# A change to a kernel

A Trainium2 kernel in raw Bass. Each change is traced through the code before it is run; then its result is given, and at the end why.

## The inputs

The reference program's inputs, by name, type and shape:

~~~text
x: float32 [16, 56, 128]
ctx_768: float32 [16, 1500, 96]
L0_xattn_w_qkv: float32 [128, 384]
L0_xattn_b_qkv: float32 [384]
L0_xattn_w_so: float32 [128, 128]
L0_xattn_b_so: float32 [128]
L0_xattn_w_q: float32 [128, 128]
L0_xattn_b_q: float32 [128]
L0_xattn_w_k: float32 [96, 128]
L0_xattn_b_k: float32 [128]
L0_xattn_w_v: float32 [96, 128]
L0_xattn_b_v: float32 [128]
L0_xattn_w_co: float32 [128, 128]
L0_xattn_b_co: float32 [128]
L0_xattn_w1: float32 [128, 512]
L0_xattn_b1: float32 [512]
L0_xattn_w2: float32 [512, 512]
L0_xattn_b2: float32 [512]
L0_xattn_w3: float32 [512, 128]
L0_xattn_b3: float32 [128]
L0_xattn_ln_g: float32 [128]
L0_xattn_ln_b: float32 [128]
L1_xattn_Wq: float32 [128, 1024]
L1_xattn_Wk: float32 [96, 1024]
L1_xattn_Wv: float32 [96, 1024]
L1_xattn_Wo: float32 [1024, 128]
L1_xattn_bo: float32 [128]
L1_xattn_gamma: float32 [128]
L1_xattn_beta: float32 [128]
~~~

## The kernel

This version passes the check below. Parts that the changes do not touch are left out, as marked.

~~~python
from contextlib import ExitStack
import itertools
import numpy as np
import concourse.bass as bass
from concourse import mybir
from concourse.alu_op_type import AluOpType as ALU
ACT = mybir.ActivationFunctionType
AX = mybir.AxisListType
F32 = mybir.dt.float32
F16 = mybir.dt.float16
BF16 = mybir.dt.bfloat16
B, SQ, D = 16, 56, 128
# ... lines 13 to 17 left out
TOK = B * SQ
TP = 2 * SQ
NT = B // 2
HALF = TOK // 2
NQ = H * SQ
KC = 125
NC = SK // KC
KP = 128
SP = 500
# ... lines 27 to 32 left out
QT = NQ // 128
MR = 2 * QT
# ... lines 35 to 39 left out
def shape_table():
# ... lines 41 to 44 left out
    t[:, C_MM:C_M16] = (r >= 96) * (r < 96 + MR) * ((r - 96) % QT == np.arange(QT))
# ... lines 46 to 49 left out
def wait_for(eng, sem, count):
    if isinstance(count, int) and count <= 0:
        return
    eng.wait_ge(sem, count)
def spread(ap, dim, n):
    shape = list(ap.shape)
    return ap.unsqueeze(dim).broadcast_to(shape[:dim] + [n] + shape[dim:])
def over_pairs(eng, body, before=(), last=1):
    for i, par in before:
        body(i, par)
    for par in (0, 1):
# ... lines 61 to 67 left out
def inside(i, par, ahead):
    return not isinstance(i, int) or 0 <= 2 * i + par + ahead < B
def program(nc, table, x, ctx_768, w_qkv, b_qkv, w_so, b_so, w_q, b_q, w_k, b_k, w_v, b_v, w_co, b_co,
            w1, b1, w2, b2, w3, b3, ln_g, ln_b, Wq, Wk, Wv, Wo, bo, gamma, beta, out):
    with ExitStack() as ctx:
# ... lines 73 to 78 left out
        PS = ctx.enter_context(nc.psum_tensor("PS", [128, 8, 512], F32))
        tab = sb("tab", [128, C_END])
        ident = tab[:, C_ID:C_M4]
# ... lines 82 to 111 left out
        cx = sb_in(cross, "cx", [KC, 2, NC, DC])
# ... lines 113 to 115 left out
        Kst = sb_in(cross, "Kst", [96 + MR, 2, G, SK], F16)
        Vst = sb_in(cross, "Vst", [KC, 2, NC, PAIRS, 32])
        m_part = sb_in(cross, "m_part", [128, QT, NSP])
        mtop = sb_in(cross, "mtop", [128, QT])
        mhigh = sb_in(cross, "mhigh", [128, QT], F16)
        mneg = sb_in(cross, "mneg", [128, MR])
        Os = sb_in(cross, "Os", [128, 5 * SQ])
        rs = sb_in(cross, "rs", [SQ, 4, 4])
        an = sb_in(cross, "an", [TURN, 2, 4, 2, DH0])
        x_steps = sem("x_steps")
        cx_in = [sem("cx_in0"), sem("cx_in1")]
        k_out, kst_in = sem("k_out"), [sem(f"kst_in{part}") for part in range(NSP)]
        c_halves = nc.dram_tensor("c_halves", (B, 2, DC, NC * KP), F16, kind="Internal").ap()
        k_halves = nc.dram_tensor("k_halves", (2, D, 2, SK), F16, kind="Internal").ap()
        ct_ones, v_zero, ones_set, zeros_set = sem("ct_ones"), sem("v_zero"), sem("ones_set"), sem("zeros_set")
        ct_turned, ct_kept, ct_split, c_out = sem("ct_turned"), sem("ct_kept"), sem("ct_split"), sem("c_out")
        cx_high, cx_low, cx_blank, ct_in = sem("cx_high"), sem("cx_low"), sem("cx_blank"), sem("ct_in")
        k_made, k_high, k_split = sem("k_made"), sem("k_high"), sem("k_split")
        v_made, v_kept, q_laid, qmx_laid = sem("v_made"), sem("v_kept"), sem("q_laid"), sem("qmx_laid")
        s_filled, s_reduced = sem("s_filled"), sem("s_reduced")
        m_link, m_ready, m_turned, m_laid = sem("m_link"), sem("m_ready"), sem("m_turned"), sem("m_laid")
# ... lines 137 to 144 stand in the diff
        EARLY = 4
# ... lines 146 to 152 stand in the diff
        wqkv = sb_in(first, "wqkv", [D, 3 * D])
        bqk = sb_in(first, "bqk", [D, 2])
        SQT = sb_in(first, "SQT", [D, B, SQ])
        SKT = sb_in(first, "SKT", [D, B, SQ])
        selfa = ExitStack()
        Kbd = sb_in(selfa, "Kbd", [D, 2, 2, H // 2, SQ])
        Qp = sb_in(selfa, "Qp", [D, 2, 2, 64])
        Xd = sb_in(selfa, "Xd", [D, 2, 2, 2, SQ])
        V2 = sb_in(selfa, "V2", [TP, 2, 2, D])
        Vbd = sb_in(selfa, "Vbd", [TP, 2, 2, PAIRS, 18])
        top = sb_in(selfa, "top", [128, 2, H])
        Sm = sb_in(selfa, "Sm", [128, 2, NQ])
        Pe = sb_in(selfa, "Pe", [128, 2, NQ])
        PT = sb_in(selfa, "PT", [TP, PAIRS, 128])
        rsum = sb_in(selfa, "rsum", [128, PAIRS, 2])
        ao = sb_in(selfa, "ao", [128, PAIRS, 2, DH0])
        s_ones, s_biased = sem("s_ones"), sem("s_biased")
        s_staged, s_kbd, s_vbd = sem("s_staged"), sem("s_kbd"), sem("s_vbd")
        s_v, s_vkept, s_scores = sem("s_v"), sem("s_vkept"), sem("s_scores")
# ... lines 172 to 187 stand in the diff
            return not isinstance(n, int) or n >= 2
        def context_there(eng, n):
            if turned_by_dma(n):
                eng.wait_ge(ct_in, (n - 1) * 32)
            else:
# ... lines 193 to 199 stand in the diff
            slot, n = (par + ahead) % 2, i * 2 + par + ahead
            pool.wait_ge(cx_high, n - 1)
            nc.gpsimd.tensor_tensor(cxl[0:KC, :, 0:DC], cx[:, slot], cxh[0:KC, :, 0:DC], ALU.subtract).then_inc(cx_low, 1)
        def turn_rows(sp, i, par, ahead):
# ... lines 204 to 220 stand in the diff
            sp.dma_start(k_halves[slot], KH[:, slot]).then_inc(k_out, 16)
            sp.wait_ge(k_out, n * 16 + 16)
            lay(0)
# ... lines 224 to 240 stand in the diff
        def k_piece(pe, i, par, k, mode=LOOP):
            n = i * 2 + par + 2
            if mode == OPEN:
                pe.wait_ge(ct_split, n * 3 + k + 1)
# ... lines 245 to 254 stand in the diff
            pe.matmul(o, wkv16[:, 0, 1, :], high, start=False, stop=False)
            pe.matmul(o, wkv16[0:DC, 0, 0, :], low, start=False, stop=True).then_inc(k_made, 1)
        def value_bank(k, early):
            return (V_BANK, 4, 5)[k] if early else V_BANK
        def v_piece(pe, i, par, k, early=False):
            n, slot = i * 2 + par + 1, (par + 1) % 2
            if k == 0:
                context_there(pe, n)
                if not early:
                    pe.wait_ge(k_split, n * 3 + 3)
            elif not early:
                pe.wait_ge(v_kept, n * 3 + k)
            for c in range(4):
                high, low = cHi[0:DC + 1, slot, 4 * k + c, 0:KC], cLo[0:DC, slot, 4 * k + c, 0:KC]
                o = PS[0:KC, value_bank(k, early), c * D:(c + 1) * D]
                pe.matmul(o, high, wkv16[:, 1, 0, :], start=True, stop=False)
                pe.matmul(o, high, wkv16[:, 1, 1, :], start=False, stop=False)
                mm = pe.matmul(o, low, wkv16[0:DC, 1, 0, :], start=False, stop=True)
            mm.then_inc(v_made, 1)
        def keep_values(act, i, par, k, early=False):
            n, slot = i * 2 + par + 1, (par + 1) % 2
            act.wait_ge(v_made, n * 3 + k + 1)
# ... lines 277 to 279 left out
        def keep_context(act, i, par, k, mode):
            n, bank = i * 2 + par + 2, work_bank(None, k, mode)
            act.wait_ge(ct_turned, n * 3 + k + 1)
            if k == 0:
                wait_for(act, c_out, (n - 1) * 32)
            nc.scalar.copy(cHi[0:DC, par, 4 * k:4 * k + 4, 0:KC], PS[0:DC, bank, 0:SP].rearrange("p (c k) -> p c k", c=4)).then_inc(ct_kept, 1)
        def split_context(dve, i, par, k, mode):
            n, bank = i * 2 + par + 2, work_bank(None, k, mode)
            dve.wait_ge(ct_kept, n * 3 + k + 1)
            nc.vector.tensor_tensor(cLo[0:DC, par, 4 * k:4 * k + 4, 0:KC], PS[0:DC, bank, 0:SP].rearrange("p (c k) -> p c k", c=4),
                                    cHi[0:DC, par, 4 * k:4 * k + 4, 0:KC], ALU.subtract).then_inc(ct_split, 1)
        def keep_keys(act, i, par, k, mode=LOOP):
            n, bank = i * 2 + par + 2, work_bank(K_BANK, k, mode)
            act.wait_ge(k_made, n * 3 + k + 1)
            if k == 0:
                wait_for(act, k_out, (n - 1) * 16)
            nc.scalar.activation(KH[:, par, 0, k * SP:(k + 1) * SP], PS[:, bank, 0:SP], ACT.Identity, scale=1 / WS).then_inc(k_high, 1)
        def split_keys(dve, i, par, k, mode=LOOP):
            n, bank = i * 2 + par + 2, work_bank(K_BANK, k, mode)
            dve.wait_ge(k_high, n * 3 + k + 1)
            nc.vector.scalar_tensor_tensor(out=KH[:, par, 1, k * SP:(k + 1) * SP], in0=PS[:, bank, 0:SP], scalar=1 / WS,
                                           in1=KH[:, par, 0, k * SP:(k + 1) * SP], op0=ALU.mult, op1=ALU.subtract).then_inc(k_split, 1)
        def lay_queries(pool, i, par):
            nc.gpsimd.tensor_tensor(Qmx[:, par].rearrange("p (h q) -> p h q", h=H),
                                    Qall[:].rearrange("p (b q) -> p b q", b=B)[:, bass.ds(i * 2 + par + 2, 1), :].broadcast_to([D, H, SQ]),
                                    spread(tab[:, C_M16:C_MV], 2, SQ), ALU.mult).then_inc(qmx_laid, 1)
        def lay_own_keys(t, slot, j):
            nc.gpsimd.tensor_tensor(Kbd[:, slot, j], SKT[:, bass.ds(t * 2 + j, 1), :].broadcast_to([D, H // 2, SQ]),
                                    spread(tab[:, C_M8:C_END], 2, SQ), ALU.mult).then_inc(s_kbd, 1)
# ... lines 309 to 313 left out
        with nc.Block() as block:
            @block.sync
            def _(sp):
# ... lines 317 to 320 left out
                load_context(sp, -1, 0, 2)
# ... lines 322 to 325 left out
                load_context(sp, -1, 0, 3)
            @block.gpsimd
            def _(pool):
# ... lines 329 to 332 left out
                nc.gpsimd.memset(Kst[96:96 + MR].bitcast(F32), TWO_ONES).then_inc(ones_set, 1)
# ... lines 334 to 338 left out
            def _(pe):
                pe.wait_ge(table_in, 16)
                pe.wait_ge(x_in, 16)
                for t in range(NT):
                    mm = pe.transpose(PS[:, t // 4, (t % 4) * TP:(t % 4 + 1) * TP], X[:, t, :], ident[0:TP, 0:TP])
# ... lines 344 to 346 left out
                for half in range(2):
# ... lines 348 to 351 left out
                    if half == 0:
                        for k in range(NSP):
                            turn_context(pe, -1, 0, k, mode=OPEN)
            @block.vector
            def _(dve):
# ... lines 357 to 365 left out
                for slot in range(2):
                    for j in range(2):
                        nc.vector.tensor_copy(Vbd[:, slot, j, :, 16:18], spread(tab[0:TP, C_MV:C_M8], 1, PAIRS)).then_inc(s_ones, 1)
                dve.wait_ge(bqk_in, 16)
                for half in range(2):
                    for at, (s, rows_of) in enumerate(((1, SKT), (0, SQT))):
                        dve.wait_ge(qk_made, 2 * half + at + 1)
                        nc.vector.tensor_scalar(rows_of[:, half * (B // 2):(half + 1) * (B // 2)].rearrange("p b q -> p (b q)"), PS[:, 2 * s + half, 0:HALF],
                                                bqk[:, s:s + 1], None, ALU.add).then_inc(qk_kept, 1)
                    if half == 0:
                        for k in range(NSP):
                            split_context(dve, -1, 0, k, mode=OPEN)
# ... lines 378 to 381 left out
            def _(act):
                act.wait_ge(wkv_in, 64)
                nc.scalar.activation(wkv16[:, :, 0, :], wkv[:], ACT.Identity, scale=WS).then_inc(wkv_high, 1)
                for k in range(NSP):
                    keep_context(act, -1, 0, k, mode=OPEN)
        LATER = 19
        def row(k):
            return spread(rows[:, k, :], 1, NT)
# ... lines 390 to 397 left out
        def there(t, ahead):
            return not isinstance(t, int) or 0 <= t + ahead < NT
        with nc.Block() as block:
            @block.sync
            def _(sp):
                store_context(sp, -1, 0, 2)
                lay_keys(sp, -1, 0, 2)
# ... lines 405 to 419 left out
            def _(pool):
                def step(t, slot):
                    if there(t, 0) and not (isinstance(t, int) and t == 0):
# ... lines 423 to 425 left out
                    if there(t, -1):
                        pool.wait_ge(s_vkept, t)
                        wait_for(pool, s_pv, t - 2)
                        for j in range(2):
                            v = nc.gpsimd.tensor_tensor(
                                Vbd[:, 1 - slot, j, :, 0:16].rearrange("p a (b c) -> p a b c", b=2),
                                V2[:, 1 - slot, j].rearrange("p (a b c) -> p a b c", a=PAIRS, b=2),
                                spread(spread(tab[0:TP, C_MV:C_M8], 1, PAIRS), 3, DH0), ALU.mult)
# ... lines 434 to 438 left out
            def _(act):
                def stage(t, slot):
                    nc.scalar.copy(Qp[:, slot, :, 0:SQ], SQT[:, bass.ds(t * 2, 2), :]).then_inc(s_staged, 1)
                    nc.scalar.copy(Xd[:, slot], spread(T128[:].rearrange("p (b q) -> p b q", b=B)[:, bass.ds(t * 2, 2), :], 2, 2)).then_inc(s_staged, 1)
                def step(t, slot):
                    if there(t, -2):
                        act.wait_ge(s_aoT, t - 1)
                        nc.scalar.copy(att[:].rearrange("p (b q) -> p b q", b=B)[:, bass.ds(t * 2 - 4, 2), :],
# ... lines 447 to 455 left out
                    if isinstance(t, int) and t == 0:
                        for k in range(NSP):
                            keep_keys(act, -1, 0, k, mode=OPEN)
# ... lines 459 to 464 left out
            def _(pe):
# ... lines 466 to 473 left out
                def first_keys():
                    pe.wait_ge(wkv_split, 1)
                    pe.wait_ge(ct_ones, 3)
                    for k in range(NSP):
                        k_piece(pe, -1, 0, k, mode=OPEN)
                def step(t, slot):
                    other = 1 - slot
                    if there(t, 0):
                        for j in range(2):
                            for half in range(2):
                                rows_of = slice(64 * half, 64 * half + 64)
# ... lines 485 to 487 left out
                    if isinstance(t, int) and t == 0:
                        first_keys()
                    if isinstance(t, int) and t == 1:
                        pe.wait_ge(k_split, NSP)
                    if there(t, -2):
                        pe.wait_ge(s_ao, t - 1)
                        pe.transpose(PS[:, SB, 256:384], ao[:].rearrange("p a b c -> p (a b c)"), ident).then_inc(s_aoT, 1)
                    if there(t, -1):
                        pe.wait_ge(s_exp, t)
                        wait_for(pe, s_pt, t * 2 - 2)
                        for p in range(PAIRS):
                            mm = pe.transpose(PS[0:TP, 4 + p // 4, (p % 4) * 128:(p % 4 + 1) * 128],
                                              Pe[:, other, p * TP:(p + 1) * TP], ident)
# ... lines 501 to 517 left out
            def _(dve):
                def step(t, slot):
                    if there(t, 0):
                        dve.wait_ge(s_v, t + 1)
                        if isinstance(t, int) and t == 0:
                            dve.wait_ge(bv_in, 16)
                        wait_for(dve, s_vbd, t - 1)
                        nc.vector.tensor_tensor(V2[:, slot], PS[0:TP, 7, 0:2 * D].rearrange("p (j d) -> p j d", j=2),
                                                spread(rows[:, R_BV, :], 1, 2), ALU.add).then_inc(s_vkept, 1)
# ... lines 527 to 531 left out
                        nc.vector.tensor_tensor(Sm[:, slot].rearrange("p (a h k) -> p a h k", a=2, h=8), sc,
                                                spread(top[:, slot].rearrange("p (a h) -> p a h", a=2), 3, SQ),
                                                ALU.subtract).then_inc(s_sm, 1)
                    if isinstance(t, int) and t == 0:
                        for k in range(NSP):
                            split_keys(dve, -1, 0, k, mode=OPEN)
                    if there(t, -1):
# ... lines 539 to 543 left out
                        nc.vector.tensor_tensor(ao[:], o[:, :, 0:16].rearrange("p a (b c) -> p a b c", b=2),
                                                spread(rsum[:], 3, DH0), ALU.mult).then_inc(s_ao, 1)
# ... lines 546 to 549 left out
        Qst = sb_in(beyond, "Qst", [96 + MR, 2, G, GH * SQ], F16)
        Qmx = sb_in(beyond, "Qmx", [D, 2, NQ], F16)
        Pb = sb_in(beyond, "Pb", [KC, NPB, NQ])
        cxh = sb_in(beyond, "cxh", [128, NC, KP], F16)
# ... lines 554 to 559 left out
        def turn_normed(pe, tile_ready, done, base=0):
            for t in range(NT):
                pe.wait_ge(tile_ready, base + t + 1)
                mm = pe.transpose(PS[:, t // 4, (t % 4) * TP:(t % 4 + 1) * TP], normed[:, t, :], ident[0:TP, 0:TP])
# ... lines 564 to 569 left out
        def add_and_sum(dve, link, tag, made):
            for half in range(2):
                dve.wait_ge(made, half + 1)
                tiles = range(4 * half, 4 * half + 4)
                at = slice(tiles[0], tiles[-1] + 1)
# ... lines 575 to 612 left out
        with nc.Block() as block:
# ... lines 614 to 623 left out
            def _(pe):
# ... lines 625 to 634 left out
                for k in range(NSP):
                    turn_context(pe, -1, 1, k, mode=BESIDE_Q)
            @block.vector
            def _(dve):
# ... lines 639 to 645 left out
                for k in range(NSP):
                    split_context(dve, -1, 1, k, mode=BESIDE_Q)
            @block.scalar
            def _(act):
                norm_root(act, a_var, a_root)
                for k in range(NSP):
                    keep_values(act, -1, 1, k, early=True)
                keep_turned_act(act, a_turned, a_kept_act, 0)
                act.wait_ge(a_all, 1)
                nc.scalar.activation(Qall[:].rearrange("p (h c) -> p h c", h=2), PS[:, 6:8, 0:HALF], ACT.Identity, bias=bq[:, 0:1]).then_inc(a_high, 1)
                for k in range(NSP):
                    keep_context(act, -1, 1, k, mode=BESIDE_Q)
        with nc.Block() as block:
            @block.sync
            def _(sp):
                for block_row in range(2):
                    for g in range(G):
# ... lines 663 to 674 stand in the diff
            def _(pool):
                def body(i, par):
                    b = i * 2 + par
                    if inside(i, par, 1):
                        slot, n = (par + 1) % 2, b + 1
                        wait_for(pool, st_done, b * NC * 2)
                        if isinstance(i, int) and i < 0:
                            pool.wait_ge(q_in, 16 * 3 * G)
                        wait_for(pool, m_laid, b + 1)
                        for g in range(G):
                            q = nc.gpsimd.tensor_tensor(
                                Qst[0:96, slot, g].rearrange("p (j q) -> p j q", j=GH),
                                Q16[:, g, :].rearrange("p (b q) -> p b q", b=B)[:, bass.ds(n, 1), :].broadcast_to([96, GH, SQ]),
                                spread(tab[0:96, C_M4:C_MM], 2, SQ), ALU.mult)
                        q.then_inc(q_laid, 1)
# ... lines 690 to 697 stand in the diff
            def _(pe):
                def scores_t(i, par, c):
                    n = i * 2 + par
                    if c == 0:
                        for part in range(NSP):
                            pe.wait_ge(kst_in[part], n * 48 + 48)
                        pe.wait_ge(q_laid, n + 1)
                        pe.wait_ge(m_laid, n + 1)
                    for half in range(2):
                        u = 2 * c + half
                        wait_for(pe, exp_done, n * 2 * NC + u - 2)
                        for g in (2 * half, 2 * half + 1):
                            mm = pe.matmul(PS[0:KC, u % 3, (g % 2) * 224:(g % 2 + 1) * 224],
                                           Kst[:, par, g, c * KC:(c + 1) * KC], Qst[:, par, g, :], start=True, stop=True)
                        mm.then_inc(st_done, 1)
                def values(i, par, c):
                    n = i * 2 + par
                    pe.wait_ge(exp_done, (n * NC + c) * 2 + 2)
                    if c == 0:
                        pe.wait_ge(v_kept, n * 3 + 3)
                        wait_for(pe, o_kept, n)
                    for p in range(PAIRS):
                        mm = pe.matmul(PS[32 * (p % 4):32 * (p % 4) + 32, OB, (p // 4) * TP:(p // 4 + 1) * TP],
                                       Vst[:, par, c, p, :], Pb[:, c % NPB, p * TP:(p + 1) * TP],
                                       start=(c == 0 and p < 4), stop=(c == NC - 1), skip_group_check=True)
                    mm.then_inc(pv_done, 1)
# ... lines 724 to 731 stand in the diff
                        pe.wait_ge(k_high, n * 3 + part + 1)
# ... lines 733 to 742 stand in the diff
                def turn_attention(n):
                    pe.wait_ge(an_ready, n + 1)
                    pe.transpose(PS[:, WB, 0:TURN], an[:].rearrange("p a b c d -> p (a b c d)"), ident[0:TURN, 0:TURN]).then_inc(an_turned, 1)
# ... lines 746 to 752 stand in the diff
                    at_start = not has_b
                    for c in range(NC + LAG0):
                        pieces = [(k, 1) for k in (BESIDE_START if at_start else BESIDE)[c]] if has_1 else []
                        pieces += [(k, 2) for k in BESIDE_NEXT[c]] if has_2 else []
                        if has_b and c < NC:
                            scores_t(i, par, c)
                        if has_1 and c == 11:
                            turn_maximum(i, par)
                        for k, ahead in pieces[:1]:
                            score_piece(i, par, k, ahead)
# ... lines 763 to 772 stand in the diff
                            turn_attention(b - 1)
# ... lines 774 to 780 stand in the diff
                def keep_output(n):
                    act.wait_ge(pv_done, n * NC + NC)
                    nc.scalar.copy(Os[:, 0:4 * SQ], PS[:, OB, 0:4 * SQ]).then_inc(o_kept, 1)
                def keep_attention(n):
                    act.wait_ge(an_turned, n + 1)
                    nc.scalar.copy(att[:].rearrange("p (b q) -> p b q", b=B)[:, bass.ds(n, 1), :],
                                   PS[:, WB, 0:SQ].unsqueeze(1)).then_inc(att_kept, 1)
                def body(i, par):
                    b = i * 2 + par
                    has_b, has_1, has_2, has_old = inside(i, par, 0), inside(i, par, 1), inside(i, par, 2), inside(i, par, -1)
                    at_start = not has_b
                    if has_b and has_old:
                        keep_output(b - 1)
                    for c in range(NC + LAG0):
                        for half in range(2) if has_b and c < NC else ():
                            u = 2 * c + half
                            act.wait_ge(st_done, b * 2 * NC + u + 1)
                            if half == 0:
# ... lines 799 to 808 stand in the diff
                            keep_values(act, i, par, V_AT[c])
                over_pairs(act, body, before=((-1, 1),), last=2)
                keep_output(B - 1)
                keep_attention(B - 1)
            @block.vector
            def _(dve):
                def reduce_piece(i, par, k, ahead):
                    n = i * 2 + par + ahead
                    dve.wait_ge(s_filled, n * NPC + k + 1)
                    if k == 0:
                        wait_for(dve, m_link, n * 2)
                    t, part = PIECES[k]
                    nc.vector.tensor_reduce(m_part[:, t, part:part + 1], PS[:, 6 + k % 2, 0:SP], AX.X, ALU.max).then_inc(s_reduced, 1)
                def normalise(n):
                    dve.wait_ge(o_turned, n + 1)
                    w = PS[0:SQ, WB, :].rearrange("p (k t c) -> p k t c", k=4, t=4)
                    nc.vector.reciprocal(rs[:].unsqueeze(3), w[:, :, :, 16:17]).then_inc(r_ready, 1)
                    dve.wait_ge(r_ready, n + 1)
                    wait_for(dve, an_turned, n)
                    for j in range(2):
                        a = nc.vector.tensor_tensor(an[0:SQ, :, :, j, :], w[:, j::2, :, j * DH0:(j + 1) * DH0],
                                                    spread(rs[:, j::2, :], 3, DH0), ALU.mult)
                    a.then_inc(an_ready, 1)
                def highest(n):
                    dve.wait_ge(s_reduced, n * NPC + NPC)
                    nc.vector.tensor_reduce(mtop[:], m_part[:], AX.X, ALU.max).then_inc(m_link, 1)
                    dve.wait_ge(m_link, n * 2 + 1)
                    nc.vector.tensor_copy(mhigh[:], mtop[:]).then_inc(m_link, 1)
                    dve.wait_ge(m_link, n * 2 + 2)
                    wait_for(dve, m_turned, n)
                    nc.vector.tensor_scalar(mneg[:, 0:QT], mhigh[:], -1.0, None, ALU.mult)
                    nc.vector.tensor_tensor(mneg[:, QT:], mhigh[:], mtop[:], ALU.subtract).then_inc(m_ready, 1)
# ... lines 841 to 847 stand in the diff
                    has_b, has_1, has_2, has_old = inside(i, par, 0), inside(i, par, 1), inside(i, par, 2), inside(i, par, -1)
                    at_start = not has_b
                    for c in range(NC + LAG0):
                        pieces = [(k, 1) for k in (BESIDE_START if at_start else BESIDE)[c]] if has_1 else []
# ... lines 852 to 859 stand in the diff
                            reduce_piece(i, par, k, ahead)
                        if has_1 and c == 10:
                            highest(b + 1)
                        if has_1 and c == 11:
                            lay_highest(b + 1, (par + 1) % 2)
                over_pairs(dve, body, before=((-1, 1),))
                normalise(B - 1)
        beyond.close()
        cross.close()
        late = ExitStack()
        QK = late.enter_context(nc.sbuf_tensor("QK", [DC, 2, B, H, SQ], F16))
        d_cx = sb_in(late, "d_cx", [KC, 2, NC, DC])
        cNh = sb_in(late, "cNh", [KC, 2, NC, DC + 1], F16)
        cTh = sb_in(late, "cTh", [DC + MR, 2, NC, KP], F16)
        cTl = sb_in(late, "cTl", [DC, 2, NC, KP], F16)
        Qh = sb_in(late, "Qh", [DC + MR, 2, NQ], F16)
        Ql = sb_in(late, "Ql", [DC, 2, NQ], F16)
        m21 = sb_in(late, "m21", [128, QT, NSP])
# ... lines 878 to 881 left out
        PIECES1 = [(t, part) for part in range(NSP) for t in range(QT)]
        def load_halves(sp, i, par, half, queries_made=None, ahead=False):
            slot, n = (par + 1) % 2, i * 2 + par + 1
            keys, queries = ((cTh, Qh), (cTl, Ql))[half]
            if half == 0 and not ahead:
# ... lines 887 to 889 left out
            if queries_made is not None:
                sp.wait_ge(queries_made, H)
            sp.dma_start(queries[0:DC, slot].rearrange("p (h q) -> p h q", h=H).unsqueeze(1), QK[:, half, at]).then_inc(n_in[half][slot], 16)
        def score_piece1(pe, i, par, k):
            slot, n = (par + 1) % 2, i * 2 + par + 1
            t, part = PIECES1[k]
# ... lines 896 to 898 left out
            pe.matmul(PS[:, S1[k % 2], 0:SP], Qh[0:DC, slot, t * 128:(t + 1) * 128], cTh[0:DC, slot, 4 * part:4 * part + 4, 0:KC],
                      start=True, stop=True).then_inc(n_fill, 1)
        def reduce_piece1(dve, i, par, k):
# ... lines 902 to 905 left out
            t, part = PIECES1[k]
            nc.vector.tensor_reduce(m21[:, t, part:part + 1], PS[:, S1[k % 2], 0:SP], AX.X, ALU.max).then_inc(n_red, 1)
# ... lines 908 to 933 left out
        with nc.Block() as block:
            @block.sync
            def _(sp):
# ... lines 937 to 940 left out
                sp.dma_start(d_cx[:, 0], ctx_768[0].rearrange("(p c) d -> p c d", c=NC)).then_inc(n_cx[0], 16)
                load_halves(sp, -1, 1, 0, g_high)
                load_halves(sp, -1, 1, 1, g_low)
                load_halves(sp, 0, 0, 0, ahead=True)
                load_halves(sp, 0, 0, 1, ahead=True)
            @block.gpsimd
            def _(pool):
                nc.gpsimd.memset(cTh[96:96 + MR].bitcast(F32), TWO_ONES).then_inc(n_ones, 1)
# ... lines 949 to 957 left out
            def _(pe):
                project_tiles(pe, att, wco[:], c_proj)
                for src, arrived, made, bank, rows_in in (
                        (Wqs, wq1_in, wqT_made, 2, D), (Wks, wk1_in, wkT_made, 4, DC), (Wvs, wv1_in, wvT_made, 6, DC)):
                    pe.wait_ge(arrived, 16)
                    for t in range(8):
                        mm = pe.transpose(PS[:, bank + t // 4, (t % 4) * rows_in:(t % 4 + 1) * rows_in],
                                          src[:, t * 128:(t + 1) * 128], ident[0:rows_in, 0:rows_in])
# ... lines 966 to 1019 left out
            def _(act):
                for made, kept, out_, bank, rows_in in ((wqT_made, wqT_kept, WqT, 2, D), (wkT_made, wkT_kept, WkT, 4, DC), (wvT_made, wvT_kept, WvT, 6, DC)):
                    act.wait_ge(made, 1)
                    nc.scalar.copy(out_[:].rearrange("p (a b) c -> p a (b c)", a=2), PS[:, bank:bank + 2, 0:4 * rows_in]).then_inc(kept, 1)
# ... lines 1024 to 1050 left out
            def _(dve):
# ... lines 1052 to 1070 left out
                for n in range(2 * H):
                    dve.wait_ge(g_high, n + 1)
                    half, h = divmod(n, H)
                    at = slice(8 * half, 8 * half + 8)
# ... lines 1075 to 1084 left out
        mt1 = sb_in(late, "mt1", [128, QT])
        mh1 = sb_in(late, "mh1", [128, QT], F16)
        mn1 = sb_in(late, "mn1", [128, MR])
        r7 = sb_in(late, "r7", [128, 8])
        On = sb_in(late, "On", [128, QT, DC])
# ... lines 1090 to 1102 left out
        def turned_parts(k):
            cut, rest = divmod(4 * 128, SQ)
            src = PS[0:DC, W1]
            if k == 0:
                return ((slice(0, cut), slice(0, SQ), src[:, 0:cut * SQ].rearrange("p (h q) -> p h q", q=SQ)),
                        (cut, slice(0, rest), src[:, cut * SQ:512]))
            return ((cut, slice(rest, SQ), src[:, 0:SQ - rest]),
                    (slice(cut + 1, H), slice(0, SQ), src[:, SQ - rest:NQ - 512].rearrange("p (h q) -> p h q", q=SQ)))
        with nc.Block() as block:
            @block.sync
            def _(sp):
                def load_context(i, par):
                    slot, n = par, i * 2 + par + 2
                    wait_for(sp, n_st, (n - 2) * 2 * NC + 2 * (LAG + 2))
                    sp.dma_start(d_cx[:, slot], ctx_768[n].rearrange("(p c) d -> p c d", c=NC)).then_inc(n_cx[slot], 16)
                def body(i, par):
                    if inside(i, par, 0) and inside(i, par, 1) and not (isinstance(i, int) and i == 0 and par == 0):
                        load_halves(sp, i, par, 0)
                        load_halves(sp, i, par, 1)
                    if inside(i, par, 2):
                        load_context(i, par)
                    if par == 0 and not (isinstance(i, int) and i <= 0):
# ... lines 1125 to 1132 left out
            def _(pool):
                def body(i, par):
                    b = i * 2 + par
                    for c in range(NC):
                        if inside(i, par, 0) and not low_on_dve[c]:
# ... lines 1138 to 1140 left out
                        if inside(i, par, 1) and c == 4:
# ... lines 1142 to 1146 left out
            def _(pe):
                def scores_t(i, par, c, half):
# ... lines 1149 to 1153 left out
                    at, cols = slice(c * KC, (c + 1) * KC), slice(half * HALF, (half + 1) * HALF)
# ... lines 1155 to 1158 left out
                def values(i, par, c, tiles):
# ... lines 1160 to 1168 left out
                    for t in tiles:
                        o = PS[:, O1 + t // 4, (t % 4) * ON:(t % 4) * ON + DC + 1]
                        cols = slice(t * 128, (t + 1) * 128)
# ... lines 1172 to 1175 left out
                    if tiles[-1] == QT - 1:
                        mm.then_inc(n_pv, 1)
                def turn_output(n, k):
                    pe.wait_ge(n_on, n + 1)
                    if k == 1:
                        pe.wait_ge(n_ot, n * 2 + 1)
                    for t in range(4 * k, min(4 * k + 4, QT)):
                        mm = pe.transpose(PS[0:DC, W1, (t % 4) * 128:(t % 4 + 1) * 128], On[:, t, :], ident)
                    mm.then_inc(n_oturned, 1)
                def project(t):
                    pe.wait_ge(n_ot, t * 4 + 4)
                    for h in range(H):
                        for o, w in ((OTh, 0), (OTh, 1), (OTl, 0)):
                            mm = pe.matmul(PS[0:TP, W1, 0:D], o[:, h].rearrange("p j q -> p (j q)"), Wvo16[:, w, h, :],
                                           start=(h == 0 and w == 0 and o is OTh), stop=(h == H - 1 and o is OTl))
                    mm.then_inc(n_proj, 1)
                def turn_maximum(i, par):
                    n = i * 2 + par + 1
                    pe.wait_ge(n_mready, n + 1)
                    if inside(i, par, 0) and inside(i, par, -1):
# ... lines 1196 to 1198 left out
                    pe.matmul(PS[96:96 + MR, W1, 0:128], mn1[:], ident, start=True, stop=True).then_inc(n_mturned, 1)
                def body(i, par):
                    b = i * 2 + par
                    has_b, has_1, has_old = inside(i, par, 0), inside(i, par, 1), inside(i, par, -1)
                    for c in range(NC + LAG):
# ... lines 1204 to 1210 left out
                        if has_b and has_old and c in (4, 6):
                            turn_output(b - 1, (c - 4) // 2)
# ... lines 1213 to 1223 left out
                pe.wait_ge(n_ot, B * 2 - 2)
                turn_output(B - 1, 0)
                turn_output(B - 1, 1)
                project(NT - 1)
            @block.scalar
            def _(act):
                def body(i, par):
                    b = i * 2 + par
                    has_b, has_1, has_old = inside(i, par, 0), inside(i, par, 1), inside(i, par, -1)
# ... lines 1233 to 1246 left out
                def keep_old(i, par, k):
# ... lines 1248 to 1252 left out
                    for heads, queries, bank in turned_parts(k):
                        o = nc.scalar.copy(OTh[:, heads, old, queries], bank)
# ... lines 1255 to 1259 left out
            def _(dve):
                def finish_batch(n):
# ... lines 1262 to 1267 left out
                    for k in range(2):
                        m = nc.vector.scalar_tensor_tensor(out=On[:, 4 * k:4 * k + 4 - k, :], in0=o[k][:, :, 0:DC], scalar=SCALE1,
                                                           in1=spread(r7[:, 4 * k:4 * k + 4 - k], 2, DC), op0=ALU.mult, op1=ALU.mult)
                    m.then_inc(n_on, 1)
                def split_old(i, par, k):
                    n, old = i * 2 + par - 1, (par + 1) % 2
                    dve.wait_ge(n_oth, n * 2 + k + 1)
                    for heads, queries, bank in turned_parts(k):
                        o = nc.vector.tensor_tensor(OTl[:, heads, old, queries], bank, OTh[:, heads, old, queries], ALU.subtract)
# ... lines 1277 to 1284 left out
                def body(i, par):
                    b = i * 2 + par
                    has_b, has_1, has_old = inside(i, par, 0), inside(i, par, 1), inside(i, par, -1)
# ... lines 1288 to 1290 left out
                    def negate_maximum():
# ... lines 1292 to 1300 left out
                        nc.vector.tensor_scalar(mn1[:, 0:QT], mh1[:], -1.0, None, ALU.mult)
                        nc.vector.tensor_tensor(mn1[:, QT:], mh1[:], mt1[:], ALU.subtract).then_inc(n_mready, 1)
                    def lay_maximum():
                        n = b + 1
                        dve.wait_ge(n_mturned, n + 1)
                        nc.vector.tensor_tensor(Qh[96:96 + MR, slot].rearrange("p (t q) -> p t q", t=QT),
                                                spread(PS[96:96 + MR, W1, 0:128], 1, QT),
                                                spread(tab[96:96 + MR, C_MM:C_M16], 2, 128), ALU.mult).then_inc(n_mlaid, 1)
# ... lines 1309 to 1327 left out
                finish_batch(B - 1)
# ... lines 1329 to 1332 left out
_INS = ['x', 'ctx_768', 'L0_xattn_w_qkv', 'L0_xattn_b_qkv', 'L0_xattn_w_so', 'L0_xattn_b_so', 'L0_xattn_w_q',
# ... lines 1334 to 1337 left out
def kernel(**inputs):
# ... lines 1339 to 1347 left out
    args.append(nc.dram_tensor("out_0", (B, SQ, D), F32, kind="ExternalOutput").ap())
# ... lines 1349 to 1351 left out
~~~

## The check

Each version is built for the chip and then run in the instruction-level simulator with its race detector on. The run must end, and the outputs must be finite and agree with the reference within bounds. A version can fail by a data race, a semaphore race, a deadlock, NaN or inf, wrong values, a read of memory that it has not written, or a refusal by the build. The simulator fills memory that was never written with NaN and refuses most reads of bytes that still belong to an earlier tile.

## Change 1, to the kernel above

~~~diff
--- before.py
+++ after.py
@@ -137,8 +137,9 @@
         st_done, exp_done, pv_done = sem("st_done"), sem("exp_done"), sem("pv_done")
         o_kept, o_turned, r_ready, an_ready, an_turned, att_kept = (
             sem("o_kept"), sem("o_turned"), sem("r_ready"), sem("an_ready"), sem("an_turned"), sem("att_kept"))
-        OB, WB, WB2, MB = 4, 5, 3, 7
-        K_BANK, V_BANK = (WB2, WB, WB2), WB2
+        OB, WB, WB2 = 4, 5, 3
+        M_AT = slice(128, 256)
+        K_BANK, V_BANK = WB2, WB2
         V_AT = {0: 0, 1: 1, 2: 2}
         PIECES = [(t, part) for part in range(NSP) for t in range(QT)]
         NPC = len(PIECES)
@@ -146,7 +147,8 @@
         def beside(first, counts):
             ends = list(itertools.accumulate(counts, initial=first))
             return [range(lo, hi) for lo, hi in zip(ends, ends[1:])]
-        BESIDE = beside(EARLY, (2, 2, 2, 2, 1, 2, 1, 2, 2, 1, 0, 0, 0, 0))
+        BESIDE = beside(EARLY, (2, 2, 2, 2, 1, 2, 1, 2, 1, 2, 0, 0, 0, 0))
+        K_AT = {4: 0, 6: 1, 8: 2}
         BESIDE_START = beside(0, (3, 2, 2, 2, 2, 2, 2, 2, 2, 2, 0, 0, 0, 0))
         BESIDE_NEXT = beside(0, (0,) * 12 + (2, 2))
         first = ctx.enter_context(ExitStack())
@@ -172,16 +174,23 @@
         s_top, s_sm, s_exp, s_turned, s_pt = sem("s_top"), sem("s_sm"), sem("s_exp"), sem("s_turned"), sem("s_pt")
         s_pv, s_rsum, s_ao, s_aoT, s_att = sem("s_pv"), sem("s_rsum"), sem("s_ao"), sem("s_aoT"), sem("s_att")
         SB = 6
-        def load_context(sp, i, par, ahead):
+        def load_context(sp, i, par, ahead, in_loop=False):
             slot, pair, n = (par + ahead) % 2, i + (par + ahead) // 2, i * 2 + par + ahead
             if isinstance(n, int):
                 wait_for(sp, ct_turned, min(n - 1, 2) * 3)
-            sp.dma_start(cx[:, slot], ctx_768[n].rearrange("(p c) d -> p c d", c=NC)).then_inc(cx_in[slot], 16)
+            if in_loop:
+                sp.wait_ge(v_made, (n - 2) * 3)
+            for half in range(2):
+                if in_loop and half == 1:
+                    sp.wait_ge(cx_low, n - 3)
+                sp.dma_start(cx[:, slot, 6 * half:6 * half + 6], ctx_768[n].rearrange("(p c) d -> p c d", c=NC)[:, 6 * half:6 * half + 6]).then_inc(cx_in[slot], 16)
         def store_context(sp, i, par, ahead):
             slot, n = (par + ahead) % 2, i * 2 + par + ahead
             context_there(sp, n)
             at = bass.ds(n, 1)
             for half, rows_of in enumerate((cHi, cLo)):
+                if half == 1:
+                    wait_for(sp, c_out, (n - 1) * 32)
                 sp.dma_start(c_halves[at, half].rearrange("b p k -> p b k"),
                              rows_of[0:DC, slot:slot + 1].rearrange("p s c k -> p s (c k)")).then_inc(c_out, 16)
         def turned_by_dma(n):
@@ -193,7 +202,7 @@
                 eng.wait_ge(ct_split, n * 3 + 3)
         def round_rows(act, i, par, ahead):
             slot, pair, n = (par + ahead) % 2, i + (par + ahead) // 2, i * 2 + par + ahead
-            act.wait_ge(cx_in[slot], pair * 16 + 16)
+            act.wait_ge(cx_in[slot], pair * 32 + 32)
             wait_for(act, ct_in, (n - 2) * 32)
             nc.scalar.copy(cxh[0:KC, :, 0:DC], cx[:, slot]).then_inc(cx_high, 1)
         def split_rows(pool, i, par, ahead):
@@ -204,17 +213,11 @@
             slot, n = (par + ahead) % 2, i * 2 + par + ahead
             for natural, turned in ((cxh, cHi), (cxl, cLo)):
                 sp.dma_start_transpose(turned[:, slot], natural[:].rearrange("p c d -> p (c d)")).then_inc(ct_in, 16)
-        def lay_keys(sp, i, par, ahead, turn_next=False):
+        def lay_keys(sp, i, par, ahead):
             slot, n = (par + ahead) % 2, i * 2 + par + ahead
             def lay(part):
                 cols = slice(part * SP, (part + 1) * SP)
                 for block_row, half in enumerate((0, 1, 0)):
-                    if part == 0 and block_row == 1:
-                        sp.wait_ge(c_out, n * 32 + 32)
-                    if part == 1 and block_row == 1:
-                        wait_for(sp, v_made, n * 3)
-                    if part == 1 and block_row == 2 and inside(i, par, 3):
-                        wait_for(sp, cx_low, n)
                     sp.dma_start(Kst[32 * block_row:32 * block_row + 32, slot, :, cols],
                                  k_halves[slot, :, half, cols].rearrange("(g r) k -> r g k", g=G)).then_inc(kst_in[part], 16)
             sp.wait_ge(k_split, n * 3 + 3)
@@ -224,17 +227,15 @@
             for part in (1, 2):
                 wait_for(sp, st_done, ((n - 2) * NC + (part + 1) * 4) * 2)
                 lay(part)
-                if part == 1 and turn_next:
-                    turn_rows(sp, i, par, 3)
         LOOP, BESIDE_Q, OPEN = range(3)
-        def work_bank(banks, k, mode):
+        def work_bank(bank, k, mode):
             if mode == OPEN:
                 return 4 + k
-            return (4, 5, 2)[k] if mode == BESIDE_Q else banks[k]
+            return (4, 5, 2)[k] if mode == BESIDE_Q else bank
         def turn_context(pe, i, par, k, mode):
             slot, pair, n = par, i + 1, i * 2 + par + 2
             if k == 0:
-                pe.wait_ge(cx_in[slot], pair * 16 + 16)
+                pe.wait_ge(cx_in[slot], pair * 32 + 32)
             for c in range(4):
                 mm = pe.transpose(PS[0:DC, work_bank(None, k, mode), c * KC:(c + 1) * KC], cx[:, slot, 4 * k + c, :], ident[0:KC, 0:KC])
             mm.then_inc(ct_turned, 1)
@@ -245,10 +246,8 @@
             elif k == 0:
                 context_there(pe, n)
                 pe.wait_ge(v_kept, n * 3)
-            elif k == 1:
-                wait_for(pe, att_kept, n - 3)
             else:
-                pe.wait_ge(k_split, n * 3 + 1)
+                pe.wait_ge(k_split, n * 3 + k)
             o = PS[:, work_bank(K_BANK, k, mode), 0:SP].rearrange("p (c k) -> p c k", c=4)
             high, low = cHi[0:DC + 1, par, 4 * k:4 * k + 4, 0:KC], cLo[0:DC, par, 4 * k:4 * k + 4, 0:KC]
             pe.matmul(o, wkv16[:, 0, 0, :], high, start=True, stop=False)
@@ -663,12 +662,16 @@
                         sp.dma_start(Q16[32 * block_row:32 * block_row + 32, g, :], Qall[32 * g:32 * g + 32, :]).then_inc(q_in, 16)
                 for g in range(G):
                     sp.dma_start(Q16[64:96, g, :], Qrest[32 * g:32 * g + 32, :]).then_inc(q_in, 16)
+                load_context(sp, -1, 1, 3)
                 def body(i, par):
-                    if inside(i, par, 3):
-                        load_context(sp, i, par, 3)
+                    if inside(i, par, 4):
+                        load_context(sp, i, par, 4, in_loop=not (isinstance(i, int) and i < 0))
                     if inside(i, par, 2):
                         store_context(sp, i, par, 2)
-                        lay_keys(sp, i, par, 2, turn_next=inside(i, par, 3))
+                    if inside(i, par, 3):
+                        turn_rows(sp, i, par, 3)
+                    if inside(i, par, 2):
+                        lay_keys(sp, i, par, 2)
                 over_pairs(sp, body, before=((-1, 1),), last=2)
                 sp.wait_ge(c_out, 32 * B)
             @block.gpsimd
@@ -690,8 +693,10 @@
                     if inside(i, par, 2):
                         wait_for(pool, s_filled, (b + 1) * NPC)
                         lay_queries(pool, i, par)
-                    if inside(i, par, 3):
+                    if isinstance(i, int) and i < 0:
                         split_rows(pool, i, par, 3)
+                    if inside(i, par, 4):
+                        split_rows(pool, i, par, 4)
                 over_pairs(pool, body, before=((-1, 1),), last=2)
                 norm_to_residual(pool, x_steps, R_CO)
             @block.tensor
@@ -724,8 +729,6 @@
                 def score_piece(i, par, k, ahead):
                     slot, n = (par + ahead) % 2, i * 2 + par + ahead
                     t, part = PIECES[k]
-                    if k == 1:
-                        wait_for(pe, m_laid, n)
                     if k == 0:
                         pe.wait_ge(qmx_laid, n + 1)
                     if t == 0:
@@ -733,10 +736,9 @@
                     wait_for(pe, s_reduced, n * NPC + k - 1)
                     pe.matmul(PS[:, 6 + k % 2, 0:SP], Qmx[:, slot, t * 128:(t + 1) * 128],
                               KH[:, slot, 0, part * SP:(part + 1) * SP], start=True, stop=True).then_inc(s_filled, 1)
-                def turn_output(n, k_before):
+                def turn_output(n):
                     pe.wait_ge(o_kept, n + 1)
-                    if k_before is not None:
-                        pe.wait_ge(k_split, k_before)
+                    wait_for(pe, att_kept, n)
                     for k in range(4):
                         mm = pe.transpose(PS[0:TURN, WB, k * 128:(k + 1) * 128], Os[:, k * SQ:k * SQ + TURN], ident)
                     mm.then_inc(o_turned, 1)
@@ -746,7 +748,7 @@
                 def turn_maximum(i, par):
                     n = i * 2 + par + 1
                     pe.wait_ge(m_ready, n + 1)
-                    pe.matmul(PS[96:96 + MR, MB, 0:128], mneg[:], ident, start=True, stop=True).then_inc(m_turned, 1)
+                    pe.matmul(PS[96:96 + MR, WB, M_AT], mneg[:], ident, start=True, stop=True).then_inc(m_turned, 1)
                 def body(i, par):
                     b = i * 2 + par
                     has_b, has_1, has_2, has_old = inside(i, par, 0), inside(i, par, 1), inside(i, par, 2), inside(i, par, -1)
@@ -763,10 +765,10 @@
                         if has_b and c % 2 == 1 and c >= LAG0 + 1:
                             values(i, par, c - LAG0 - 1)
                             values(i, par, c - LAG0)
-                        if has_2 and 3 <= c < 6:
-                            k_piece(pe, i, par, c - 3)
+                        if has_2 and c in K_AT:
+                            k_piece(pe, i, par, K_AT[c])
                         if has_b and has_old and c == 6:
-                            turn_output(b - 1, b * 3 + 8 if has_2 else None)
+                            turn_output(b - 1)
                         if has_1 and not at_start and c in V_AT:
                             v_piece(pe, i, par, V_AT[c])
                         if has_b and has_old and c == 8:
@@ -774,7 +776,7 @@
                         for k, ahead in pieces[1:]:
                             score_piece(i, par, k, ahead)
                 over_pairs(pe, body, before=((-1, 1),))
-                turn_output(B - 1, None)
+                turn_output(B - 1)
                 turn_attention(B - 1)
             @block.scalar
             def _(act):
@@ -799,10 +801,12 @@
                                 wait_for(act, pv_done, b * NC + c - NPB + 1)
                             nc.scalar.activation(Pb[:, c % NPB, half * HALF:(half + 1) * HALF], PS[0:KC, u % 3, 0:HALF],
                                                  ACT.Exp, scale=SCALE0).then_inc(exp_done, 1)
-                        if c == 6 and inside(i, par, 3):
+                        if c == 0 and at_start:
                             round_rows(act, i, par, 3)
-                        if has_2 and 3 <= c < 6:
-                            keep_keys(act, i, par, c - 3)
+                        if c == NC and inside(i, par, 4):
+                            round_rows(act, i, par, 4)
+                        if has_2 and c in K_AT:
+                            keep_keys(act, i, par, K_AT[c])
                         if has_b and has_old and c == 8:
                             keep_attention(b - 1)
                         if has_1 and not at_start and c in V_AT:
@@ -841,7 +845,7 @@
                 def lay_highest(n, slot):
                     dve.wait_ge(m_turned, n + 1)
                     nc.vector.tensor_tensor(Qst[96:96 + MR, slot].rearrange("p g c -> p (g c)").rearrange("p (t q) -> p t q", t=QT),
-                                            spread(PS[96:96 + MR, MB, 0:128], 1, QT),
+                                            spread(PS[96:96 + MR, WB, M_AT], 1, QT),
                                             spread(tab[96:96 + MR, C_MM:C_M16], 2, 128), ALU.mult).then_inc(m_laid, 1)
                 def body(i, par):
                     b = i * 2 + par
@@ -852,8 +856,8 @@
                         pieces += [(k, 2) for k in BESIDE_NEXT[c]] if has_2 else []
                         for k, ahead in pieces[:1]:
                             reduce_piece(i, par, k, ahead)
-                        if has_2 and 4 <= c < 7:
-                            split_keys(dve, i, par, c - 4)
+                        if has_2 and c - 1 in K_AT:
+                            split_keys(dve, i, par, K_AT[c - 1])
                         if has_b and has_old and c == 7:
                             normalise(b - 1)
                         for k, ahead in pieces[1:]:
~~~

### Trace

1. Diff in order.
 - Banks: `MB` goes; the maximum moves from bank 7 to `WB` (bank 5), columns 128:256. `K_BANK` becomes bank 3 throughout.
 - `BESIDE` moves one piece from c=9 to c=8; `K_AT = {4: 0, 6: 1, 8: 2}`.
 - `load_context` splits into two DMAs on `cx_in[slot]`, with waits on `v_made` and `cx_low`; consumers wait for `pair * 32 + 32`.
 - `store_context` gains a `c_out` wait before its second half.
 - `lay_keys` loses its waits on `c_out`, `v_made` and `cx_low`, and `turn_next`.
 - SP body: loads 4 ahead, stores 2 ahead, turns rows 3 ahead, then lays keys.
 - Pool and ACT: `split_rows`/`round_rows` run 4 ahead, plus one 3 ahead at the start.
 - PE, ACT, DVE: key pieces at c=4, 6, 8 (split one step later); `score_piece` loses `m_laid`; `turn_output` trades `k_split` for `att_kept`.

2. `BESIDE`: the old and new counts both sum to 16 (2+2+2+2+1+2+1+2+1+2 = 16 wait positions, less none changed); only c=8 and c=9 swap. The piece total is unchanged.

3. `cx_in` counts. Batches 0 and 1 have pair 0, so the wait is 32. Batch 2 comes from `load_context(sp, -1, 1, 3)`: slot 0, pair -1 + 4//2 = 1, wait 64. Batch 3 in body -1 is slot 1, pair 1, wait 64. Two DMAs of 16 per batch match. Does `inside(i, par, 4)` overrun with a register i? With `last=2` and the loop taken to stop at i=5, n reaches 10+1+4 = 15 < 16; lines 61 to 67 are left out, so the loop end is read from `last`.

4. Is the first half of an in-loop load safe against `split_rows` still reading that slot? In body b, n = b+4 replaces batch b+2, whose split ran on Pool in body b-2. The load waits for `v_made` >= (b+2)*3, made by PE in body b at c=2. PE passed `q_laid` >= b+1 at c=0, incremented by Pool in body b-1, after that split. Each Q7 core takes Pool instructions in order and an instruction completes only when all cores have finished, as the Trainium skill's GPSIMD page states. The chain closes the slot reuse.

5. Bank 5 sharing. `turn_output` at c=6 waits for `o_kept` and `att_kept` n; `turn_attention` at c=8 follows `an_ready`; the maximum is written at c=11. Does `lay_highest` still read bank 5 when the next `turn_output` writes? PE in the next body passes `m_laid` >= n+1 in `scores_t` at c=0, so that read is done. Does the maximum matmul meet ACT's read in `keep_attention`? At c=11 it is behind `m_ready`, and DVE's `highest` waits only on score reductions. ACT's read is at c=8, while PE's `scores_t` at c=11 waits for `exp_done` of u=20 and 21, which ACT issues after that read on a strict FIFO queue. That orders them.

6. Now `turn_rows`. Its whole body is three lines: `slot, n = ...`, `for natural, turned in ((cxh, cHi), (cxl, cLo)):` and `sp.dma_start_transpose(...).then_inc(ct_in, 16)`. The hunk is contiguous from the body of `turn_rows` to `lay_keys`, so no wait hides inside. Which wait makes `cxh` and `cxl` ready?

7. Counts: `round_rows` for batch n leaves `cx_high` at n-1 and `split_rows` leaves `cx_low` at n-1 (batch 2 gives 1). Formerly `lay_keys` for n = b+2 held `wait_for(sp, cx_low, n)`, which is b+2, exactly the split of batch b+3, before `turn_rows(sp, i, par, 3)`. That line is removed.

8. First trip, body(-1, 1), SP order: load batch 2; load batch 3 behind `ct_turned` >= 6; store batch 1 behind `ct_split` >= 6, with the new `c_out` wait at 0 and so skipped; then `turn_rows` of batch 2. Both waits belong to turns made in earlier blocks. Nothing waits on `cx_in`, `cx_high` or `cx_low`.

9. Meanwhile ACT runs `round_rows` of batch 2 at c=0 behind `cx_in[0]` >= 64, and only then writes `cxh[0:KC]`; Pool writes `cxl` after `cx_high` >= 1. The load was issued moments earlier, and the Trainium skill's DMA page gives about 2 µs of fixed cost per transfer. The transposes therefore read `cxh` and `cxl` with nothing ordering them against those writes, and very likely before them.

10. Does a later body repair it? In body b, `cx_low` >= n-3 with n = b+4 is b+1, the split of batch b+2, one short of batch b+3. The `v_made` wait orders ACT's rounding through `keep_values`, but not Pool's split, which follows `q_laid` in Pool body b-1. The gap on `cxl` recurs.

11. The removed `c_out` wait: turning batch b+3 overwrites the slot that the store of b+1 reads, needing `c_out` >= (b+2)*32. The new wait reaches (b+1)*32, and later stores outstanding on `c_out` can help meet it, since DMAs on one queue do not complete in order. That is a second exposure (also a semaphore one), met from body 0 on.

12. Weighing: the unordered `cxh`/`cxl` access in body -1 comes first and holds on every schedule. Stale or NaN contents would follow from it, but the conflicting ACT and Pool writes against the transposes' reads should be reported first. The `c_out` weakness comes later. The forecast is a data race on `cxh`/`cxl`.

Verdict before the run: it fails with a data race (chance of passing: 4 in 100).

### Result

The version failed with a data race.

~~~text
RaceCondition: Single-core race (core 0)
WRITE(cxh) without proper synchronization with prior op READ(cxh) that updates ct_in to 16, but this WRITE only waited on ct_in >= 0. The prior op is SDMA packets on HWDGE queue of SP (qSPDynamicHW) engines 0,1,2,3,4,5,6,7,8,9,10,11,12,13,14,15 (#62 on engine 0).
Prior Instruction I-1046 :  SP DmaTransposeAnt out=[dt.float16@cHi_set:[[3072, 128], [128, 12], [1, 128]]] in=[dt.float16@cxh_set:[[1536, 128], [1, 1536]]] tile_src_rows=16 tile_src_cols=128  update:S[ct_in]+=16
Current Instruction I-3561 : ACT TensorCopy wait:S[cx_in0]>=64 out=[dt.float16@cxh_set:[[1536, 125], [128, 12], [1, 96]]] in=[dt.float32@cx_set:[[2304, 125], [1, 1152]]]  update:S[cx_high]++1
~~~

## Trying a fix

Step 9 found this: batch 2's `turn_rows` reads `cxh` (I-1046) before ACT's `round_rows` (I-3561, `ct_in` >= 0) writes it. Turning n needs `cx_low` >= n-1, all earlier stores on `c_out`, and `v_made` >= (n-1)*3, which batch 15 lacks because body 12 loads nothing.

~~~diff
--- before.py
+++ after.py
@@ -190,6 +190,6 @@
             at = bass.ds(n, 1)
             for half, rows_of in enumerate((cHi, cLo)):
-                if half == 1:
-                    wait_for(sp, c_out, (n - 1) * 32)
+                if half == 0:
+                    wait_for(sp, c_out, n * 32)
                 sp.dma_start(c_halves[at, half].rearrange("b p k -> p b k"),
                              rows_of[0:DC, slot:slot + 1].rearrange("p s c k -> p s (c k)")).then_inc(c_out, 16)
@@ -212,4 +212,6 @@
         def turn_rows(sp, i, par, ahead):
             slot, n = (par + ahead) % 2, i * 2 + par + ahead
+            sp.wait_ge(cx_low, n - 1)
+            sp.wait_ge(v_made, (n - 1) * 3)
             for natural, turned in ((cxh, cHi), (cxl, cLo)):
                 sp.dma_start_transpose(turned[:, slot], natural[:].rearrange("p c d -> p (c d)")).then_inc(ct_in, 16)
~~~

Batch 2 waits for `cx_low` 1, which follows `cx_high`, so both sources are written. In body b the store waits until `c_out` reaches (b+2)*32 with nothing else outstanding, and `v_made` reaches (b+2)*3, freeing the turned slot. Pool split batch b+3 in body b-1, so no cycle appears. The remaining risk is a hidden ordering gap in the left-out lines or in the shared banks. Chance of passing: 82 in 100.

The patched version passed the check.

The run confirms the `cx_low` wait as a cure; it was not run on a chip. "all earlier stores on `c_out`" overstates the need: `lay_keys` already waits on `k_out`. By the same `k_out` wait the earlier stores have landed before SP reaches the moved `c_out` wait, so that wait holds nothing back and no part of the cure rests on it. No run tested the `v_made` wait alone; its body 12 rests on left-out loop bounds. `cx_low` >= n-3 in `load_context` is now redundant.

## Why change 1 failed

Here, where SP issues the transposes and ACT and Pool write their source, a transpose must be ordered after the writes of its source for that very batch, by a wait of its own or by an earlier one on its engine. The message shows the read of `cxh` unordered against the write; for `cxl` the code shows the same. Before the change, `wait_for(sp, cx_low, n)` inside `lay_keys` stood before every `turn_rows`, and that one count covered both rounding and splitting, since `split_rows` follows `round_rows`. The change deletes that wait and puts `turn_rows` ahead of `lay_keys`.

A chip would be harmed: by the code, the transposes can take `cxh` and `cxl` before they are filled.

The trace in hindsight. The forecast was right. Steps 6 to 9 decided it.

Step 1 has the `BESIDE` move backwards: c=8 goes from 2 to 1 and c=9 from 1 to 2, so the piece moves from c=8 to c=9.

Step 2's "both sum to 16" is false: each sums to 17, which with `EARLY` makes 21.

Step 3's loop end rested on left-out lines.

Step 4's "after that split" fails at b=0: batch 2's split follows `q_laid` in Pool body -1, leaving the first half of batch 4's load uncovered. In the patched version, the wait in `turn_rows` in body -1 closes this.

Step 5's "only on score reductions" is false: `highest` also waits on `m_link` and `m_turned`. Its "u=20 and 21" are counts, covering exponentials up to u=20; the order still holds.

Step 10's recurring gap is real: the patched `cx_low` >= n-1 in `turn_rows` asks for b+2 in body b, the split of batch b+3, where `n - 3` in `load_context` stopped one short.

Step 11 counts `c_out` correctly but is false in calling it an exposure. In body b-1, `lay_keys` issues the `k_halves` store after the store of batch b+1 and waits for it with `sp.wait_ge(k_out, n * 16 + 16)`. The Trainium skill's DMA page says that when a later descriptor on one queue of an engine completes, an earlier one has finished reading, and that a semaphore increment lands only after every earlier write from that engine. Stores of 96 and 128 partitions both use all 16 engines. The reads of the slot, and the increments of `c_out` for batch b+1, are therefore done before batch b+3 is turned into it.

To carry over. When a prefetch moves a batch earlier and waits are deleted with the old helper, compute for the first body, a loop body and the last bodies which semaphore value proves that the buffer's producers finished for that very batch, not the one before.
